# A change to a kernel

A Trainium2 kernel in Tile for eight cores. Each change is traced through the code before it is run; then its result is given, and at the end why.

## The inputs

From the reference program:

~~~python
kernel_name = 'mk_xattn_ffn_d1_seqx_r4_6b7252'
~~~

The reference program's inputs, by name, type and shape, before any split over the cores:

~~~text
x: bfloat16 [2, 512, 1024]
ctx_4096: bfloat16 [2, 1024, 1024]
L0_xattn_x1_scale: bfloat16 [1]
L0_xattn_x1_zp: bfloat16 [1]
L0_xattn_x2_scale: bfloat16 [1]
L0_xattn_x2_zp: bfloat16 [1]
L0_ffn_gate_w: bfloat16 [8, 1024]
L0_ffn_base_w: bfloat16 [1024, 1024]
L0_ffn_base_b: bfloat16 [1024]
L0_ffn_lora_A: bfloat16 [8, 16, 1024]
L0_ffn_lora_B: bfloat16 [8, 1024, 16]
~~~

## The kernel

This version passes the check below.

~~~python
from concourse import bass, mybir
from concourse.libnrt import PhysicalAddress, get_dma_mask_from_physical, logical_to_physical_core_id
from concourse.masks import make_identity
F32 = mybir.dt.float32
BF16 = mybir.dt.bfloat16
F16 = mybir.dt.float16
ALU = mybir.AluOpType
AF = mybir.ActivationFunctionType
ET = mybir.EngineType
P = 128
D = 1024
E = 8
R = 16
EPS = 1e-5
OFF = 1024.0
HALF = 512
Q = 256
AG = R + 1
QR = 32
CQ = (1, 0, 2, 3)
def input_shard_spec():
    return {
        "x": ("core_a", ("core_b", "hbm"), None),
        "ctx_4096": ("core_a", None, None),
        "L0_ffn_lora_B": (None, ("core_a", "core_b", "hbm"), None),
        "L0_ffn_lora_A": (("core_a", "core_b", "hbm"), None, None),
        "L0_ffn_gate_w": (("core_a", "core_b", "hbm"), None),
    }
def _phys(logical, arm):
    return logical_to_physical_core_id(logical % 128, arm.node_id_4, trn_type="TRN2")
def kernel(tc, ins, outs):
    nc = tc.nc
    out = outs[0][:, :, :].flatten_outer_dims()
    x = ins["x"][:, :, :].flatten_outer_dims()
    ctx = ins["ctx_4096"][:, :, :].flatten_outer_dims()
    W = ins["L0_ffn_base_w"][:, :]
    Bv = ins["L0_ffn_base_b"]
    A = ins["L0_ffn_lora_A"][:, :, :]
    LB, G = ins["L0_ffn_lora_B"][:, :, :], ins["L0_ffn_gate_w"][:, :]
    sc = [ins[f"L0_xattn_{n}"] for n in ("x1_scale", "x2_scale", "x2_zp", "x1_zp")]
    v, s, g, pe, sy = nc.vector, nc.scalar, nc.gpsimd, nc.tensor, nc.sync
    with (
        tc.sbuf_pool(name="const", bufs=1) as cp,
        tc.sbuf_pool(name="work", bufs=1) as wp,
        tc.psum_pool(name="pst", bufs=3) as pst,
        tc.psum_pool(name="psm", bufs=1) as psm,
    ):
        def col(nm, n=1, dt=F32):
            return cp.tile([P, n], dt, name=nm)
        eva = wp.tile([P, 8, 9, AG + 1], BF16, name="eva")
        ev = [wp.tile([P, 8, 8, QR], BF16, name=f"ev{q}") for q in range(4)]
        BT = wp.tile([P, 8, 1, P], BF16, name="BT")
        res = [wp.tile([P, 8, Q], BF16, name=f"res{q}") for q in range(4)]
        mine = [wp.tile([P, Q], BF16, name=f"mine{q}") for q in range(4)]
        srow = cp.tile([1, 4], BF16, name="srow")
        idh = cp.tile([P, P], F16, name="idh")
        W2 = 2 * QR
        wa = wp.tile([W2 + AG, D], BF16, name="wa")
        def load_scal(eng, i):
            eng.dma_start(srow[:, i : i + 1], sc[i][:].rearrange("(a b) -> a b", b=1))
        with tc.manual_schedule():
            for i in (0, 3):
                load_scal(g, i)
            g.dma_start(wa[W2 + R :, :], G)
            make_identity(nc, idh[:])
        with (
            tc.manual_schedule(),
            tc.collective(
                replica_groups=[list(range(8))],
                shared_outs=[t[:] for t in [eva, BT] + ev + res],
                sems=16,
            ) as cc,
        ):
            nhalf = col("nhalf")
            v.memset(nhalf[:], -0.5)
            zt = cp.tile([P, HALF], BF16, name="zt")
            v.memset(zt[:], 0.0)
            R2 = cp.tile([P, P], BF16, name="R2")
            v.memset(R2[:], 0.0)
            bvt = wp.tile([P, D], BF16, name="bvt")
            v.memset(bvt[:], 0.0)
            ws = wp.tile([P, D], BF16, name="ws")
            v.memset(ws[2 * QR :], 0.0)
            onesm = cp.tile([P, P], BF16, name="onesm")
            v.memset(onesm[:], 1.0)
            sha = wp.tile([P, 9, QR + AG + 1], BF16, name="sha")
            v.memset(sha[:, :, QR + AG :], 0.0)
            xt = wp.tile([P, D], BF16, name="xt")
            cv = ctx.rearrange("(h p j) n -> p h j n", h=2, j=4)
            ct = [wp.tile([P, 2, D], BF16, name=f"ct{c}") for c in range(4)]
            lbt = wp.tile([P, E, R], BF16, name="lbt")
            def load_ctx(lo, hi):
                c, n = lo // 2048, hi - lo
                sy.dma_start(
                    ct[c][:].rearrange("p j n -> p (j n)")[:, lo % 2048 : lo % 2048 + n],
                    cv[:, c // 2].rearrange("p j n -> p (j n)")[:, lo % 4096 : lo % 4096 + n],
                )
            Wv = W.rearrange("(q r i) d -> q r i d", q=4, i=QR)
            def load_w(eng, dst, pair):
                pid = eng.partition_id()
                eng.dma_start(dst, Wv[pair : pair + 2, bass.ds(pid, 1)].rearrange("q r i d -> q (r i) d"))
            for h in range(2):
                sy.dma_start(xt[:, h * HALF : (h + 1) * HALF], x[:, h * HALF : (h + 1) * HALF])
            load_ctx(0, 1408)
            load_scal(sy, 1)
            load_scal(sy, 2)
            load_ctx(1408, 2048)
            load_ctx(2 * D, 3 * D)
            sy.dma_start(wa[W2 : W2 + R, :], A.rearrange("e r d -> (e r) d"))
            for j in range(3, 8):
                load_ctx(j * D, (j + 1) * D)
            warm = col("warm")
            s.activation(warm[:], zt[:, 0:1], AF.Sigmoid)
            onesc = col("onesc", 1, F16)
            v.memset(onesc[:], 1.0)
            onesr = cp.tile([1, P], BF16, name="onesr")
            v.memset(onesr[:], 1.0)
            wmean = cp.tile([P, 8, QR], BF16, name="wmean")
            v.memset(wmean[:], 0.0)
            v.memset(wa[0:1, 0:Q], 0.0)
            load_w(s, wa[0:W2], 0)
            sy.dma_start(lbt[:], LB.rearrange("e p r -> p e r"))
            load_w(sy, ws[0:W2], 2)
            sy.dma_start(bvt[0:1], Bv[:].rearrange("(a b) -> a b", a=1))
            idb = cp.tile([P, P], BF16, name="idb")
            dummy = psm.tile([P, HALF], F32, name="o1")
            def keep_warm(n):
                for _ in range(n):
                    pe.matmul(dummy[:], zt[:, 0:P], zt[:], start=True, stop=True)
            smt = psm.tile([P, HALF], F32, name="sm")
            scal = psm.tile([P, 8], F32, name="o0")
            keep_warm(7)
            pe.matmul(scal[:, 0:3], onesr[:], srow[:, 0:3], start=True, stop=True)
            st1 = cp.tile([P, 2, 6], F32, name="st1")
            for h in range(2):
                v.bn_stats(st1[:, h, :], xt[:, h * HALF : (h + 1) * HALF])
            mv1 = col("mv1", 2)
            v.bn_aggr(mv1[:], st1[:])
            rs = col("rs", 2)
            zo = col("zo", 2)
            sv = col("sv")
            rs1, z1o, rs2, z2o = rs[:, 0:1], zo[:, 0:1], rs[:, 1:2], zo[:, 1:2]
            rstd1 = col("rstd1")
            ve1 = col("ve1")
            nm1 = col("nm1")
            v.tensor_scalar(ve1[:], mv1[:, 1:2], EPS, None, op0=ALU.add)
            g.tensor_tensor(rstd1[:], ve1[:], nhalf[:], op=ALU.pow)
            v.reciprocal(rs[:], scal[:, 0:2])
            v.tensor_scalar(z2o, scal[:, 2:3], OFF, None, op0=ALU.add)
            v.tensor_copy(sv[:], scal[:, 0:1])
            v.tensor_copy(idb[:], idh[:])
            keep_warm(1)
            v.tensor_scalar(nm1[:], mv1[:, 0:1], -1.0, None, op0=ALU.mult)
            rcs, cs0, hif, ff, cs = (col(nm) for nm in ("rcs", "cs0", "hif", "ff", "cs"))
            hib = col("hib", 1, BF16)
            L = cp.tile([P, P], BF16, name="L")
            v.tensor_mul(rcs[:], rs1, rs2)
            v.tensor_mul(cs0[:], sv[:], scal[:, 1:2])
            pe.matmul(smt[:, 0:1], onesr[:], srow[:, 3:4], start=True, stop=True)
            keep_warm(1)
            v.tensor_copy(hib[:], rcs[:])
            v.tensor_scalar(z1o, smt[:, 0:1], OFF, None, op0=ALU.add)
            nz1 = col("nz1")
            q2 = [wp.tile([P, 2, D], F16, name=f"q2_{c}") for c in range(4)]
            def p1(eng, b, lo=0, hi=D):
                o_, i_ = q2[b // 2][:, b % 2, lo:hi], ct[b // 2][:, b % 2, lo:hi]
                if eng is s:
                    s.activation(o_, i_, AF.Identity, scale=rs2, bias=z2o)
                else:
                    eng.tensor_scalar(o_, i_, rs2, z2o, op0=ALU.mult, op1=ALU.add)
            y = [psm.tile([P, HALF], F32, name=f"y{h}") for h in range(2)]
            q1 = wp.tile([P, D], F16, name="q1")
            q1T = wp.tile([P, 2, 4, P], F16, name="q1T")
            def p2(b, lo=0, hi=D):
                o_ = q2[b // 2][:, b % 2, lo:hi]
                v.tensor_scalar(o_, o_, OFF, OFF + 255.0, op0=ALU.max, op1=ALU.min)
            def mm1(b, hs=(0, 1)):
                for h in hs:
                    pe.matmul(
                        y[h][:],
                        q1T[:, b // 4, b % 4, :],
                        q2[b // 2][:, b % 2, h * HALF : (h + 1) * HALF],
                        start=False,
                        stop=b == 7,
                    )
            a1 = col("a1")
            v.tensor_mul(a1[:], rstd1[:], rs1)
            v.tensor_copy(hif[:], hib[:])
            nb1 = col("nb1")
            v.tensor_scalar(nb1[:], nm1[:], a1[:], z1o, op0=ALU.mult, op1=ALU.add)
            v.tensor_mul(ff[:], cs0[:], hif[:])
            p1(s, 0)
            p1(g, 1)
            shw = wp.tile([P, 3, 8, QR], BF16, name="shw")
            tpa = pst.tile([P, 8, W2 + AG + 1], BF16, name="tp")
            for k in range(8):
                pe.transpose(tpa[:, k, 0 : W2 + AG], wa[:, k * P : (k + 1) * P], idb[0 : W2 + AG, 0 : W2 + AG])
            lg = smt[:, P : P + E * AG].rearrange("p (e r) -> p e r", r=AG)
            rsum = scal[:, 4:5]
            wsum = smt[:, 272 : 272 + QR + AG]
            tpq = [pst.tile([P, 4, P], F16, name="tp") for _ in range(2)]
            def quant(eng, h):
                sl = slice(h * HALF, (h + 1) * HALF)
                eng.tensor_scalar(q1[:, sl], xt[:, sl], a1[:], nb1[:], op0=ALU.mult, op1=ALU.add)
            def clamp(h):
                sl = slice(h * HALF, (h + 1) * HALF)
                v.tensor_scalar(q1[:, sl], q1[:, sl], OFF, OFF + 255.0, op0=ALU.max, op1=ALU.min)
                for j in range(4):
                    pe.transpose(tpq[h][:, j, :], q1[:, bass.ds(h * HALF + j, P, step=4)], idh[:])
            quant(v, 0)
            quant(g, 1)
            v.tensor_scalar(nz1[:], z1o, ff[:], -1.0, op0=ALU.mult, op1=ALU.mult)
            clamp(0)
            v.tensor_scalar(L[:], idb[:], hif[:], None, op0=ALU.mult)
            for h in range(2):
                sl = slice(h * HALF, (h + 1) * HALF)
                pe.matmul(y[h][:], L[:], xt[:, sl], start=True, stop=False)
            p1(g, 3)
            p1(s, 2, 0, HALF)
            s.copy(sha[:, 0:8, 0 : QR + AG], tpa[:, :, QR : W2 + AG])
            p1(s, 2, HALF, D)
            p2(0)
            def put_q1T(lo, hi):
                v.tensor_scalar(q1T[:, 0, lo:hi], tpq[0][:, lo:hi], z1o, ff[:], op0=ALU.subtract, op1=ALU.mult)
            put_q1T(0, 2)
            for k in range(8):
                pe.matmul(wsum, onesm[:], sha[:, k, 0 : QR + AG], start=k == 0, stop=k == 7)
            mm1(0)
            clamp(1)
            p2(1)
            mm1(1)
            p1(s, 4, 0, HALF + Q)
            put_q1T(2, 4)
            p2(2)
            def add_rsum(lo, hi):
                for k in range(lo, hi):
                    pe.matmul(rsum, q1T[:, k // 4, k % 4, :], onesc[:], start=k == 0, stop=k == 7)
            add_rsum(0, 4)
            mm1(2)
            wdiag = cp.tile([QR, QR], F32, name="wdiag")
            wcol = cp.tile([QR, 1], F32, name="wcol")
            v.scalar_tensor_tensor(
                wdiag[:], wsum[0:QR, 0:QR], 1.0, idb[0:QR, 0:QR], op0=ALU.mult, op1=ALU.mult, accum_out=wcol[:]
            )
            p2(3)
            mm1(3)
            s.activation(q1T[:, 1], tpq[1][:], AF.Identity, scale=ff[:], bias=nz1[:])
            s.copy(sha[:, 8, QR : QR + AG], wsum[:, QR:])
            v.tensor_copy(sha[0:QR, 8, QR + AG :], wcol[:])
            p1(g, 4, HALF + Q, D)
            def send(i, dst, src):
                return cc.remote_dma_broadcast_einops(
                    dst, src, remote_sem=cc.sems[i], repeat="R p k q -> S p R k q", local_sem=cc.sems[15]
                )
            def share(i, dst, src):
                inc = send(i, dst, src)
                cc.wait_inc(cc.sems[i], inc, acquire=[dst])
            p1(g, 5, HALF, D)
            p1(g, 6, HALF, D)
            share(0, eva[:], sha[:, :, QR:])
            p1(g, 7, HALF + Q, D)
            p2(4)
            mm1(4)
            p1(v, 5, 0, HALF)
            add_rsum(4, 8)
            p1(s, 6, 0, HALF)
            for h in (1, 0):
                p2(5, h * HALF, (h + 1) * HALF)
                mm1(5, (h,))
            v.reciprocal(cs[:], hif[:])
            p1(v, 7, 0, HALF)
            p1(s, 7, HALF, HALF + Q)
            s.copy(shw[:, 0], tpa[:, :, 0:QR])
            ecs = col("ecs")
            s.activation(R2[0:1], onesr[:], AF.Identity, scale=hif[0:1])
            s.activation(ecs[:], hif[:], AF.Square, scale=EPS**0.5)
            for h in range(2):
                p2(6, h * HALF, (h + 1) * HALF)
                mm1(6, (h,))
            sbt = cp.tile([P, 1, P], BF16, name="sbt")
            tpt = pst.tile([P, P], BF16, name="tp")
            pe.transpose(tpt[:], lbt[:].rearrange("p e r -> p (e r)"), idb[:])
            s.copy(sbt[:, 0], tpt[:])
            tpw = psm.tile([P, 2, 8, QR], BF16, name="o1")
            def turn_w():
                for c in range(2):
                    for k in range(8):
                        rows = slice(c * QR, (c + 1) * QR)
                        pe.transpose(tpw[:, c, k], ws[:, k * P : (k + 1) * P], idb[:, rows])
            mrx = col("mrx")
            v.tensor_mul(mrx[:], mv1[:, 0:1], hif[:])
            nz2o = col("nz2o")
            v.tensor_scalar(nz2o[:], z2o, -1.0, None, op0=ALU.mult)
            for h in range(2):
                p2(7, h * HALF, (h + 1) * HALF)
                mm1(7, (h,))
            ctr = col("ctr")
            v.tensor_scalar(ctr[:], rsum, nz2o[:], mrx[:], op0=ALU.mult, op1=ALU.subtract)
            turn_w()
            share(1, ev[0][:], sha[:, 0:8, 0:QR])
            share(4, BT[:], sbt[:])
            share(2, ev[1][:], shw[:, 0])
            xr = wp.tile([P, D], BF16, name="xr")
            ss = col("ss", 2)
            v.tensor_scalar(xr[:, 0:HALF], y[0][:], ctr[:], None, op0=ALU.add, op1=ALU.add, accum_out=ss[:, 0:1])
            s.activation(xr[:, HALF:], y[1][:], AF.Identity, bias=ctr[:], accum_out=ss[:, 1:2])
            ncz = col("ncz")
            corr = col("corr")
            v.tensor_mul(ncz[:], nz2o[:], cs[:])
            v.tensor_mul(corr[:], rsum, ncz[:])
            v.tensor_copy(shw[:, 1], tpw[:, 0])
            nmean = col("nmean")
            v.tensor_scalar(nmean[:], ss[:, 0:1], ss[:, 1:2], -1.0 / D, op0=ALU.add, op1=ALU.mult)
            send(3, ev[2][:], shw[:, 1])
            junk = wp.tile([P, D], BF16, name="junk")
            vv = col("vv", 2)
            for h in range(2):
                sl = slice(h * HALF, (h + 1) * HALF)
                s.activation(junk[:, sl], xr[:, sl], AF.Square, scale=D**-0.5, accum_out=vv[:, h : h + 1])
            xrT = wp.tile([P, 8, P], BF16, name="xrT")
            def turn(h):
                tpx = pst.tile([P, 4, P], BF16, name="tp")
                for k in range(4):
                    pe.transpose(tpx[:, k, :], xr[:, (h * 4 + k) * P : (h * 4 + k + 1) * P], idb[:])
                v.tensor_copy(xrT[:, h * 4 : h * 4 + 4], tpx[:])
            turn(0)
            turn(1)
            dmean = cp.tile([P, P], BF16, name="dmean")
            v.tensor_scalar(dmean[:], idb[:], nmean[:], None, op0=ALU.mult)
            v.tensor_copy(shw[:, 2], tpw[:, 1])
            m2 = col("m2")
            g.tensor_add(ecs[:], ecs[:], vv[:, 0:1])
            g.tensor_mul(m2[:], nmean[:], nmean[:])
            g.tensor_scalar(m2[:], m2[:], -1.0, ecs[:], op0=ALU.mult, op1=ALU.add)
            rstd = col("rstd")
            vs = col("vs")
            g.tensor_add(vs[:], vv[:, 1:2], m2[:])
            g.tensor_tensor(rstd[:], vs[:], nhalf[:], op=ALU.pow)
            def add_bias(lo, hi):
                h, sl = lo // HALF, slice(lo % HALF, (hi - 1) % HALF + 1)
                pe.matmul(y[h][:, sl], R2[:], bvt[:, lo:hi], start=False, stop=True, skip_group_check=True)
            add_bias(0, HALF)
            add_bias(HALF, HALF + Q)
            x2b = wp.tile([P, D], F32, name="x2b")
            def put_x2b(lo, hi):
                h, sl = lo // HALF, slice(lo % HALF, (hi - 1) % HALF + 1)
                s.activation(x2b[:, lo:hi], y[h][:, sl], AF.Identity, scale=cs[:], bias=corr[:])
            put_x2b(0, HALF)
            inc = 2 * send(3, ev[3][:], shw[:, 2])
            cc.wait_inc(cc.sems[3], inc, acquire=[ev[2][:], ev[3][:]])
            for k in range(8):
                pe.matmul(lg, xrT[:, k, :], eva[:, :, k, 0:AG], start=k == 0, stop=False)
            pe.matmul(lg, dmean[:], eva[:, :, 8, 0:AG], start=False, stop=True)
            mbs = cp.tile([P, P], BF16, name="mbs")
            mb = psm.tile([P, P], F32, name="o1")
            pe.matmul(mb[:], onesm[:], dmean[:], start=True, stop=True)
            s.copy(mbs[:], mb[:])
            o = [psm.tile([P, Q], F32, name=nm) for nm in ("o0", "o1", "y0", "y1")]
            xnT = wp.tile([P, 8, P], BF16, name="xnT")
            def mm2(q, ks=range(8)):
                for k in ks:
                    pe.matmul(o[q][:], (xnT if q else xrT)[:, k, :], ev[q][:, :, k, :], start=k == ks[0] and k in (0, 4), stop=False)
                if not q and ks[-1] == 7:
                    pe.matmul(o[q][:], mbs[:], wmean[:], start=False, stop=False)
            v.tensor_tensor(
                wmean[0:QR],
                idb[0:QR, 0:QR].unsqueeze(1).broadcast_to([QR, 8, QR]),
                eva[0:QR, :, 8, AG:].broadcast_to([QR, 8, QR]),
                op=ALU.mult,
            )
            top = col("top", 8)
            v.max(top[:], lg[:, :, R])
            gl = col("gl", E)
            v.tensor_scalar(gl[:], lg[:, :, R], 2.0, None, op0=ALU.mult)
            wm = col("wm", E)
            v.tensor_scalar(wm[:], lg[:, :, R], top[:, 1:2], 2.0, op0=ALU.is_ge, op1=ALU.mult)
            z = col("z", E)
            v.tensor_scalar(z[:], gl[:], top[:, 0:1], top[:, 1:2], op0=ALU.subtract, op1=ALU.subtract)
            lowm = cp.tile([P, E, R], F32, name="lowm")
            v.tensor_mul(lowm[:], lg[:, :, 0:R], wm[:].unsqueeze(2).broadcast_to([P, E, R]))
            mm2(0, range(6))
            def centre(eng, h):
                sl = slice(h * 4, h * 4 + 4)
                eng.tensor_tensor(xnT[:, sl], xrT[:, sl], mbs[:].unsqueeze(1).broadcast_to([P, 4, P]), op=ALU.add)
            centre(g, 1)
            sg = col("sg", E)
            s.activation(sg[:], z[:], AF.Sigmoid, scale=rstd[:])
            wl = cp.tile([P, E, R], BF16, name="wl")
            v.tensor_mul(wl[:], lowm[:], sg[:].unsqueeze(2).broadcast_to([P, E, R]))
            tpl = pst.tile([P, P], BF16, name="tp")
            pe.transpose(tpl[:], wl[:].rearrange("p e r -> p (e r)"), idb[:])
            wlT = cp.tile([P, P], BF16, name="wlT")
            v.tensor_copy(wlT[:], tpl[:])
            centre(v, 0)
            def finish(q):
                cl = slice(CQ[q] * Q, (CQ[q] + 1) * Q)
                pe.matmul(o[q][:].rearrange("p (r d) -> p r d", r=2), wlT[:], BT[:, 2 * CQ[q] : 2 * CQ[q] + 2, 0, :], start=False, stop=True)
                v.scalar_tensor_tensor(mine[q][:], o[q][:], rstd[:], x2b[:, cl], op0=ALU.mult, op1=ALU.add)
            mm2(0, range(6, 8))
            finish(0)
            mm2(1, (4, 5, 6, 7, 0, 1, 2, 3))
            finish(1)
            add_bias(HALF + Q, D)
            put_x2b(HALF, HALF + Q)
            put_x2b(HALF + Q, D)
            for q in (2, 3):
                mm2(q)
                finish(q)
            def sem(q, r):
                if r >= 4:
                    return cc.sems[5 + q]
                if q < 2 and r == 1:
                    return cc.sems[13 + q]
                return cc.sems[9 + q]
            outv = out.rearrange("(r p) f -> p r f", p=P)
            for arm in tc.SwitchCoreId([ET.Pool, ET.SP]):
                me = arm.logical % 8
                base = arm.logical - me
                if me:
                    dst = _phys(base, arm)
                    mask = get_dma_mask_from_physical(arm.pa.phys, dst)
                    pa = PhysicalAddress.from_phys(dst)
                    for q in range(4):
                        cc.remote_dma(
                            res[q][:, me, :],
                            mine[q][:],
                            remote_sem=sem(q, me),
                            pid=pa.pnc,
                            routing_id=pa.rid,
                            dma_engine_mask=mask,
                        )
                else:
                    bits = [0] + [
                        get_dma_mask_from_physical(_phys(base + r, arm), arm.pa.phys).bit_count()
                        for r in range(1, 8)
                    ]
                    def store(eng, q, lo, hi):
                        src = res[q][:, lo:hi] if lo else mine[q][:].unsqueeze(1)
                        if lo:
                            cc.wait_inc(sem(q, lo), sum(bits[lo:hi]), acquire=[src])
                        eng.dma_start(outv[:, lo:hi, CQ[q] * Q : (CQ[q] + 1) * Q], src)
                    for eng, q, lo, hi in (
                        (g, 0, 0, 1),
                        (g, 0, 1, 2),
                        (g, 1, 0, 1),
                        (sy, 0, 2, 4),
                        (g, 1, 1, 2),
                        (sy, 0, 4, 8),
                        (g, 1, 2, 4),
                        (sy, 1, 4, 8),
                        (g, 2, 0, 1),
                        (g, 3, 0, 1),
                        (sy, 2, 1, 4),
                        (sy, 2, 4, 8),
                        (sy, 3, 1, 4),
                        (sy, 3, 4, 8),
                    ):
                        store(eng, q, lo, hi)
            cc.wait_inc(
                cc.sems[15],
                6 * g.remote_dma_broadcast_local_sem_inc,
                acquire_for_writing=[sha[:], shw[:], sbt[:]],
                block_collective=True,
            )
~~~

## The check

Each version is built for the chip and then run in the instruction-level simulator with its race detector on. The run must end, and the outputs must be finite and agree with the reference within bounds. A version can fail by a data race, a semaphore race, a deadlock, NaN or inf, wrong values, a read of memory that it has not written, or a refusal by the build. The simulator fills memory that was never written with NaN and refuses most reads of bytes that still belong to an earlier tile. Tile gives a tile its slot at its first write; tiles of one tag take their slots in the order in which the code first writes them, while other ready work may be reordered; a deadlock over slots is found when the kernel is built. The race detector takes semaphore waits and drains, with what follows from them, as order. Queue order serves between TensorE's matmuls and transposes, except in the row-tile case below; on another engine it does not order a compute instruction's write after an earlier compute instruction's read, whatever the distance. It also counts as data races, when nothing orders them, two engines on one PSUM bank and 32-partition quadrant, reads included; two matmuls from different row tiles of one tiling mode into one bank and quadrant; and two Pool instructions in which different Q7 cores both read or both write the same 16 partitions, the cores being counted from each operand's start partition. A wait on an engine's compute instruction covers its earlier compute instructions. Most reads of SBUF or PSUM bytes last written under another tensor's name are refused, padding included.

## Change 1, to the kernel above

~~~diff
--- before.py
+++ after.py
@@ -279,8 +279,6 @@
                 mm1(6, (h,))
             sbt = cp.tile([P, 1, P], BF16, name="sbt")
             tpt = pst.tile([P, P], BF16, name="tp")
-            pe.transpose(tpt[:], lbt[:].rearrange("p e r -> p (e r)"), idb[:])
-            s.copy(sbt[:, 0], tpt[:])
             tpw = psm.tile([P, 2, 8, QR], BF16, name="o1")
             def turn_w():
                 for c in range(2):
@@ -296,14 +294,20 @@
                 mm1(7, (h,))
             ctr = col("ctr")
             v.tensor_scalar(ctr[:], rsum, nz2o[:], mrx[:], op0=ALU.mult, op1=ALU.subtract)
+            pe.transpose(tpt[:], lbt[:].rearrange("p e r -> p (e r)"), idb[:])
             turn_w()
             share(1, ev[0][:], sha[:, 0:8, 0:QR])
-            share(4, BT[:], sbt[:])
             share(2, ev[1][:], shw[:, 0])
             xr = wp.tile([P, D], BF16, name="xr")
             ss = col("ss", 2)
             v.tensor_scalar(xr[:, 0:HALF], y[0][:], ctr[:], None, op0=ALU.add, op1=ALU.add, accum_out=ss[:, 0:1])
             s.activation(xr[:, HALF:], y[1][:], AF.Identity, bias=ctr[:], accum_out=ss[:, 1:2])
+            g.tensor_tensor(
+                wmean[0:QR],
+                idb[0:QR, 0:QR].unsqueeze(1).broadcast_to([QR, 8, QR]),
+                eva[0:QR, :, 8, AG:].broadcast_to([QR, 8, QR]),
+                op=ALU.mult,
+            )
             ncz = col("ncz")
             corr = col("corr")
             v.tensor_mul(ncz[:], nz2o[:], cs[:])
@@ -311,12 +315,12 @@
             v.tensor_copy(shw[:, 1], tpw[:, 0])
             nmean = col("nmean")
             v.tensor_scalar(nmean[:], ss[:, 0:1], ss[:, 1:2], -1.0 / D, op0=ALU.add, op1=ALU.mult)
+            junk = wp.tile([P, D], BF16, name="junk")
+            vv = col("vv")
+            s.activation(junk[:], xr[:], AF.Square, scale=D**-0.5, accum_out=vv[:])
+            s.copy(sbt[:, 0], tpt[:])
+            share(4, BT[:], sbt[:])
             send(3, ev[2][:], shw[:, 1])
-            junk = wp.tile([P, D], BF16, name="junk")
-            vv = col("vv", 2)
-            for h in range(2):
-                sl = slice(h * HALF, (h + 1) * HALF)
-                s.activation(junk[:, sl], xr[:, sl], AF.Square, scale=D**-0.5, accum_out=vv[:, h : h + 1])
             xrT = wp.tile([P, 8, P], BF16, name="xrT")
             def turn(h):
                 tpx = pst.tile([P, 4, P], BF16, name="tp")
@@ -329,13 +333,10 @@
             v.tensor_scalar(dmean[:], idb[:], nmean[:], None, op0=ALU.mult)
             v.tensor_copy(shw[:, 2], tpw[:, 1])
             m2 = col("m2")
-            g.tensor_add(ecs[:], ecs[:], vv[:, 0:1])
             g.tensor_mul(m2[:], nmean[:], nmean[:])
             g.tensor_scalar(m2[:], m2[:], -1.0, ecs[:], op0=ALU.mult, op1=ALU.add)
             rstd = col("rstd")
-            vs = col("vs")
-            g.tensor_add(vs[:], vv[:, 1:2], m2[:])
-            g.tensor_tensor(rstd[:], vs[:], nhalf[:], op=ALU.pow)
+            g.tensor_scalar(rstd[:], vv[:], m2[:], -0.5, op0=ALU.add, op1=ALU.pow)
             def add_bias(lo, hi):
                 h, sl = lo // HALF, slice(lo % HALF, (hi - 1) % HALF + 1)
                 pe.matmul(y[h][:, sl], R2[:], bvt[:, lo:hi], start=False, stop=True, skip_group_check=True)
@@ -345,60 +346,55 @@
             def put_x2b(lo, hi):
                 h, sl = lo // HALF, slice(lo % HALF, (hi - 1) % HALF + 1)
                 s.activation(x2b[:, lo:hi], y[h][:, sl], AF.Identity, scale=cs[:], bias=corr[:])
-            put_x2b(0, HALF)
+            mbs = cp.tile([P, P], BF16, name="mbs")
+            mb = psm.tile([P, P], F32, name="o1")
             inc = 2 * send(3, ev[3][:], shw[:, 2])
             cc.wait_inc(cc.sems[3], inc, acquire=[ev[2][:], ev[3][:]])
             for k in range(8):
                 pe.matmul(lg, xrT[:, k, :], eva[:, :, k, 0:AG], start=k == 0, stop=False)
+            pe.matmul(mb[:], onesm[:], dmean[:], start=True, stop=True)
             pe.matmul(lg, dmean[:], eva[:, :, 8, 0:AG], start=False, stop=True)
-            mbs = cp.tile([P, P], BF16, name="mbs")
-            mb = psm.tile([P, P], F32, name="o1")
-            pe.matmul(mb[:], onesm[:], dmean[:], start=True, stop=True)
             s.copy(mbs[:], mb[:])
+            put_x2b(Q, HALF)
             o = [psm.tile([P, Q], F32, name=nm) for nm in ("o0", "o1", "y0", "y1")]
             xnT = wp.tile([P, 8, P], BF16, name="xnT")
             def mm2(q, ks=range(8)):
                 for k in ks:
-                    pe.matmul(o[q][:], (xnT if q else xrT)[:, k, :], ev[q][:, :, k, :], start=k == ks[0] and k in (0, 4), stop=False)
+                    pe.matmul(o[q][:], (xnT if q else xrT)[:, k, :], ev[q][:, :, k, :], start=k == 0, stop=False)
                 if not q and ks[-1] == 7:
                     pe.matmul(o[q][:], mbs[:], wmean[:], start=False, stop=False)
-            v.tensor_tensor(
-                wmean[0:QR],
-                idb[0:QR, 0:QR].unsqueeze(1).broadcast_to([QR, 8, QR]),
-                eva[0:QR, :, 8, AG:].broadcast_to([QR, 8, QR]),
-                op=ALU.mult,
-            )
+            gl = col("gl", E)
+            v.tensor_scalar(gl[:], lg[:, :, R], 2.0, None, op0=ALU.mult)
             top = col("top", 8)
             v.max(top[:], lg[:, :, R])
-            gl = col("gl", E)
-            v.tensor_scalar(gl[:], lg[:, :, R], 2.0, None, op0=ALU.mult)
+            z = col("z", E)
+            v.tensor_scalar(z[:], gl[:], top[:, 0:1], top[:, 1:2], op0=ALU.subtract, op1=ALU.subtract)
             wm = col("wm", E)
             v.tensor_scalar(wm[:], lg[:, :, R], top[:, 1:2], 2.0, op0=ALU.is_ge, op1=ALU.mult)
-            z = col("z", E)
-            v.tensor_scalar(z[:], gl[:], top[:, 0:1], top[:, 1:2], op0=ALU.subtract, op1=ALU.subtract)
             lowm = cp.tile([P, E, R], F32, name="lowm")
             v.tensor_mul(lowm[:], lg[:, :, 0:R], wm[:].unsqueeze(2).broadcast_to([P, E, R]))
-            mm2(0, range(6))
+            mm2(0)
             def centre(eng, h):
                 sl = slice(h * 4, h * 4 + 4)
                 eng.tensor_tensor(xnT[:, sl], xrT[:, sl], mbs[:].unsqueeze(1).broadcast_to([P, 4, P]), op=ALU.add)
             centre(g, 1)
             sg = col("sg", E)
             s.activation(sg[:], z[:], AF.Sigmoid, scale=rstd[:])
+            put_x2b(0, Q)
+            centre(v, 0)
             wl = cp.tile([P, E, R], BF16, name="wl")
             v.tensor_mul(wl[:], lowm[:], sg[:].unsqueeze(2).broadcast_to([P, E, R]))
             tpl = pst.tile([P, P], BF16, name="tp")
             pe.transpose(tpl[:], wl[:].rearrange("p e r -> p (e r)"), idb[:])
             wlT = cp.tile([P, P], BF16, name="wlT")
             v.tensor_copy(wlT[:], tpl[:])
-            centre(v, 0)
             def finish(q):
                 cl = slice(CQ[q] * Q, (CQ[q] + 1) * Q)
                 pe.matmul(o[q][:].rearrange("p (r d) -> p r d", r=2), wlT[:], BT[:, 2 * CQ[q] : 2 * CQ[q] + 2, 0, :], start=False, stop=True)
                 v.scalar_tensor_tensor(mine[q][:], o[q][:], rstd[:], x2b[:, cl], op0=ALU.mult, op1=ALU.add)
-            mm2(0, range(6, 8))
+            mm2(1, (0, 1, 2))
             finish(0)
-            mm2(1, (4, 5, 6, 7, 0, 1, 2, 3))
+            mm2(1, (3, 4, 5, 6, 7))
             finish(1)
             add_bias(HALF + Q, D)
             put_x2b(HALF, HALF + Q)
~~~

### Trace

1. Hunks in order.
 - The `tpt` transpose (tag `tp`) moves after `mm1(7)`, just before `turn_w()`. Its copy into `sbt` and `share(4, ...)` on sems[4] move behind the Square activation.
 - The `wmean` product moves from Vector to GpSimd, and earlier.
 - `vv` becomes [P,1], written by one Square over all 1024 columns.
 - `vs` and two GpSimd adds go. `rstd` comes from one GpSimd `tensor_scalar` with add, then pow.
 - `put_x2b(0, HALF)` splits into (Q, HALF) and (0, Q), both later.
 - The `mb` matmul (tag `o1`) moves in front of the last `lg` matmul.
 - `mm2` start becomes `k == 0`. `mm2(0)` runs whole; `mm2(1)` runs as 0-2, then 3-7 around `finish(0)`.
 - `gl`, `top`, `z`, `wm` are reordered. `centre(v, 0)` moves before `wl`.

2. `tpt` and the three `tp` slots. First-write order stays tpa, tpq[0], tpq[1], tpt, tpx, tpx, tpl. Does tpt find a free slot? The last read of tpa is `s.copy(shw[:, 0], tpa[:, :, 0:QR])`, which precedes `mm1(6)` in the code. tpq[0] ends at `put_q1T(2, 4)` and tpq[1] at the activation into `q1T[:, 1]`. All three slots are therefore releasable before the new position. tpt takes one; the two tpx take the others, and tpl needs tpt's or a tpx's release. tpt is read by `s.copy(sbt[:, 0], tpt[:])`, which on ScalarE stands behind xr's half and the Square. Those need `y[0]`, `y[1]` and `ctr`, which depend on PE work before the transpose or on Vector work not involving tpl. There is no cycle.

3. Could ScalarE read tpt's bank while PE writes it? The Trainium skill's PSUM page makes two engines on one bank and quadrant a collision. After the transpose, PE writes tpw in the `o1` bank, then tpx in two other slots, so tpt's bank has one writer and one later reader.

4. Sends and semaphores. `share(4)` sends sbt, written by the line directly above it. Every core executes 0, 1, 2, 4, 3, 3 in the same code order, and each wait counts sends of its own semaphore. If the waits sit inline on GpSimd, does the move lock cores together? The wait on sems[4] needs each core's send 4, whose producers are lbt, idb, PE and ScalarE; none depends on another core's sems[3]. The total is still six, matching `6 * g.remote_dma_broadcast_local_sem_inc`. sbt has a single write, before its send, and stays under the final `acquire_for_writing`. BT is first read in `finish(0)`, after the wait.

5. `wmean` on GpSimd. Writers: `v.memset(wmean[:], 0.0)` covers all 128 partitions, then this instruction writes 0:32. Is eva there yet? `share(0, eva[:], ...)` contains `cc.wait_inc(cc.sems[0], inc, acquire=[dst])` and stands before it. The element read, `eva[0:QR, :, 8, AG:]`, was filled on the senders by `v.tensor_copy(sha[0:QR, 8, QR + AG :], wcol[:])` ahead of send 0.
 - Shapes: idb [32,32] becomes [32,8,32] with a zero step; eva [32,8,1] becomes [32,8,32].
 - All operands are SBUF, which GpSimd needs, and all start at partition 0, so Q7 cores 0 and 1 handle their own partitions as in every other GpSimd operation here. The only reader is the last matmul of `mm2(0)`, a cross-engine dependency that Tile waits for.
 - Blocking GpSimd here for eva delays, of the sends, 4 and 3 only, and with them the GpSimd work behind it; send 0 stands before it on every core.

6. Variance arithmetic. Before: ecs + vv0 - nmean² + vv1. Now m2 = nmean² × -1 + ecs, then rstd = (vv + m2)^-0.5, with vv = Σxr²/D over both halves. ecs = EPS·hif² is no longer modified. The sum is the same up to rounding. Operands: vv fp32 [P,1] as input, m2 a [P,1] pointer, -0.5 immediate. The immediate-plus-pointer form already occurs in the m2 line, and pow on GpSimd already occurs for rstd1. The Trainium skill does not list GpSimd tensor_scalar operations, so pow in that form is a small residual doubt. `nhalf` is still used by rstd1.

7. `mb` inside the `lg` group. lg is in the `sm` bank and mb in the `o1` bank; the PSUM page says `first_mm` clears bits only over the bank of its own output. So mb's start cannot clear lg's partial sum. tpw, the earlier `o1` tile, is last read by `v.tensor_copy(shw[:, 2], tpw[:, 1])`, before this matmul in the code. That copy reads only what `turn_w` wrote, and the Vector work written before it needs no PE work from this matmul on, so the slot comes free.

8. The start flags by hand.
 - `mm2(0)`: k=0 start, 1-7 add, then ks[-1] is 7, so the mbs × wmean matmul adds; `finish(0)` adds wlT × BT with stop.
 - `mm2(1, (0, 1, 2))`: k=0 start; `finish(0)` touches bank `o0` only; k=3..7 add in `o1`.
 - q=2,3: k=0 start over the y0 and y1 banks.
 Every group starts exactly once, on its first matmul. o[0] replaces `scal`, whose last read, `v.tensor_mul(corr[:], rsum, ncz[:])`, comes earlier.

9. xnT: k 0-3 come from `centre(v, 0)` and 4-7 from `centre(g, 1)`, both written before `mm2(1)` starts. They write disjoint slices. mbs comes from ScalarE; rstd on GpSimd precedes centre, so no wait runs backwards.

10. x2b slices. `put_x2b(Q, HALF)`: h=0, slice(256, 512). `put_x2b(0, Q)`: h=0, slice(0, 256). `finish(0)` uses CQ[0]=1, columns 256:512; `finish(1)` uses 0:256. Both were written earlier under that name. `add_bias(0, HALF)` precedes both reads, and o[2] takes the `y0` slot only in `mm2(2)`, after both. The y1 sequence is unchanged.

11. Gate reorder: z needs gl and top, both written above it; wm needs top, also above; sg reads z and rstd. Tile orders these same-engine reads by semaphore. The new sequence moves no read ahead of its writer.

12. Weighing: no fault followed from the printed lines. The riskiest new access is GpSimd's read of eva for wmean, closed by the wait inside `share(0, ...)` and by send 0 preceding it on every core. What is left is the pow form in step 6. The forecast is that this version will pass.

Verdict before the run: it passes the check (chance of passing: 87 in 100).

### Result

The version was refused by the build.

~~~text
AssertionError: tensor_scalar on nc.gpsimd: op0=add and op1=pow must each be one of bypass, add, subtract, mult, max, min, is_equal, is_gt, is_ge, is_le, is_lt, the Pool engine's TENSOR_SCALAR op set (neuron-cc: NCC_IXCG966 "Instruction engine check failed (Pool)"; a bit-vector op pair is a Vector-engine-only form there, NCC_IBIR766). not_equal and the bit-vector ops run on nc.vector.tensor_scalar; divide, pow, mod and abs_max on neither engine's tensor_scalar
~~~

## Trying a fix

The message names a `tensor_scalar` on `nc.gpsimd` with op0=add and op1=pow; pow is outside the Pool op set it lists. That is the change's line `g.tensor_scalar(rstd[:], vv[:], m2[:], -0.5, op0=ALU.add, op1=ALU.pow)`. Step 6 kept this form only as a small doubt and leaned on `rstd1`, but that value comes from `g.tensor_tensor` with `nhalf`, a different instruction. The message also rules pow out of Vector's `tensor_scalar`, so moving the line there is no cure. A repair can add `vv` and `m2` first, then raise the sum to -0.5 through `tensor_tensor` with `nhalf`, which holds -0.5. The single Square and the single-column `vv` can stay. The other printed `g.tensor_scalar` calls use mult and add, both in the set.

~~~diff
--- before.py
+++ after.py
@@ -337,5 +337,7 @@
             g.tensor_scalar(m2[:], m2[:], -1.0, ecs[:], op0=ALU.mult, op1=ALU.add)
             rstd = col("rstd")
-            g.tensor_scalar(rstd[:], vv[:], m2[:], -0.5, op0=ALU.add, op1=ALU.pow)
+            vs = col("vs")
+            g.tensor_add(vs[:], vv[:], m2[:])
+            g.tensor_tensor(rstd[:], vs[:], nhalf[:], op=ALU.pow)
             def add_bias(lo, hi):
                 h, sl = lo // HALF, slice(lo % HALF, (hi - 1) % HALF + 1)
~~~

Both replacement forms stood in the passing kernel, and all their operands are [P, 1] fp32 tiles in SBUF starting at partition 0. `vs` takes one column, as it did before the change. The build stopped before any simulation, so the moved `tpt`, the `wmean` product on GpSimd and the earlier `mb` matmul are still untested. The trace's slot, bank and wait arguments for them hold on the printed lines, so a pass is likely. Chance of passing: 88 in 100.

The patched version passed the check.

The pass confirms that `pow` through `tensor_tensor` with `nhalf` is accepted here and that the whole version holds in the simulator; the patched version was not run on a chip. The patch cures the fault for the check. It gives up only the fusion of add and pow, since `vs` and one of the two removed GpSimd adds return. No run tested the other hunks singly, and no other printed line needs mending.

## Why change 1 failed

The deciding rule is that the builder checks both op slots of a GpSimd `tensor_scalar` against that instruction's own op set, and `pow` is not in it. The rule comes from the message, and it applies as the instruction is built, before any slot or semaphore question arises. Before the change these lines were protected because the power was a `tensor_tensor` on `vs`, with the constant in a column filled by `v.memset(nhalf[:], -0.5)`.

On a chip. The build refuses this version, so no program exists and nothing reaches a chip.

The trace in hindsight. Step 6 went wrong. It met the legality of the new line with "pow on GpSimd already occurs for rstd1", and so carried `pow` over from one instruction to another. The immediate-plus-pointer precedent it named, the `m2` line, uses only mult and add. It then called what remained "a small residual doubt".

The printed code held a hint. Every `pow` before the change is a `tensor_tensor` against a whole column of -0.5, though a `tensor_scalar` immediate would have saved both `nhalf` and `vs`. The step noted "`nhalf` is still used by rstd1" without asking why the column exists.

Step 12 also ranked the `eva` read as the riskiest new access and left the pow form last. The condition in step 4, "If the waits sit inline on GpSimd", does not hold for these shares: `cc.wait_inc` by default executes nothing and holds no engine. Of the sends, step 5's "Blocking GpSimd here for eva" does hold back just 4 and 3, because the `wmean` instruction itself waits on GpSimd as a reader of `eva`. The patched version keeps that placement and passes.

To carry over. When a change writes a GpSimd `tensor_scalar` with new ops, by fusing instructions or otherwise, check each op against that instruction's own op set on that engine; `pow` accepted in a `tensor_tensor` says nothing about `tensor_scalar`, where the builder refuses it.
